# A change to a kernel

A Trainium2 kernel in raw Bass. Each change is traced through the code before it is run; then its result is given, and at the end why.

## The inputs

From the reference program:

~~~python
kernel_name = 'mk_lm_tower_d1_tok_ids768_r4_3c4454'
~~~

The reference program's inputs, by name, type and shape:

~~~text
x: int32 [2, 2048]
L0_tok_color_W: float32 [4, 64]
L0_tok_shape_W: float32 [4, 64]
L0_tok_quantity_W: float32 [4, 64]
L0_tok_special_W: float32 [6, 192]
L0_attn_norm1_w: float32 [192]
L0_attn_in_proj_w: float32 [192, 920]
L0_attn_conv_w: float32 [512, 4]
L0_attn_conv_b: float32 [512]
L0_attn_dt_bias: float32 [24]
L0_attn_A_log: float32 [24]
L0_attn_D: float32 [24]
L0_attn_out_proj_w: float32 [384, 192]
L0_attn_norm2_w: float32 [192]
L0_attn_w_gate: float32 [192, 768]
L0_attn_w_up: float32 [192, 768]
L0_attn_w_down: float32 [768, 192]
L0_ffn_gate_weight: float32 [8, 192]
L0_ffn_gate_bias: float32 [8]
L0_ffn_w1: float32 [8, 128, 192]
L0_ffn_w2: float32 [8, 192, 128]
L0_ffn_w3: float32 [8, 128, 192]
L0_ffn_sw1: float32 [128, 192]
L0_ffn_sw2: float32 [192, 128]
L0_ffn_sw3: float32 [128, 192]
~~~

## The kernel

This version passes the check below. Parts that the changes do not touch are left out, as marked.

~~~python
from contextlib import ExitStack
import concourse.bass as bass
from concourse import mybir
ALU = mybir.AluOpType
ACT = mybir.ActivationFunctionType
AX_X = mybir.AxisListType.X
F32 = mybir.dt.float32
F16 = mybir.dt.float16
BF16 = mybir.dt.bfloat16
I32 = mybir.dt.int32
NB = 2
L = 2048
Q = 128
NC = L // Q
D = 192
DH, DT = 128, D - 128
V = 70
DI = 384
NH, HD = 24, 16
NS = 64
KC = 4
NM = (DI + 2 * NS) // 128
DM = 768
# ... lines 24 to 30 stand in the diff
ZD = DI + NH
COL_X = ZD
COL_G = COL_X + NM * 128
COL_U = COL_G + DM
COL_E = COL_U + DM
# ... lines 36 to 47 stand in the diff
FAR = -12000.0
EMB_SCALE = float(D) ** 0.5
PRE_V, FRONT_V, BACK_V = 3, 11, 23
PRE_P, DECAY_P = 1, 7
def later(c):
    return not (isinstance(c, int) and c == 0)
class Steps:
    def __init__(self, per):
        self.per, self.n = per, 0
    def start(self):
        self.n = 0
    def next(self, c):
        self.n += 1
        return c * self.per + self.n
    def reached(self, c):
        return c * self.per + self.n
def program(nc, tokens, position, vocab_ids, table, weights, norms, conv_w, conv_b, shared_rows, d_skip, w_out, w_down,
            w2, identity, lower_ones, head_rows, pair_rows, spread_rows, out):
    with ExitStack() as ctx:
        def sb(name, shape, dt=F32):
            return ctx.enter_context(nc.sbuf_tensor(name, shape, dt))
        def sem(name):
            return ctx.enter_context(nc.semaphore(name))
# ... lines 71 to 85 left out
        at = 2 * NH + NE
# ... lines 87 to 90 left out
        dsk = sb("dsk", [128, KT])
        spread16 = sb("spread16", [128, KT, 2, 128], F16)
        wo = sb("wo", [128, DI // 128, D])
        wd = sb("wd", [128, NF, D])
        w2t = sb("w2t", [128, NE + 1, D])
        idf = sb("idf", [128, 128])
# ... lines 97 to 102 stand in the diff
        mrows, prows = pairs_of[:, 0], pairs_of[:, 1]
        mhalf = sb("mhalf", [128, 2])
# ... lines 105 to 119 left out
        xs = sb("xs", [128, NM, NB, Q])
# ... lines 121 to 125 left out
        dl = sb("dl", [128, NB, NH])
        dt_ = sb("dt_", [128, NB, NH])
        ap_ = sb("ap_", [128, NB, NH])
        ag_ = sb("ag_", [128, NB, NH])
        ac_ = sb("ac_", [128, NB, NH])
        am_ = sb("am_", [128, NB, NH])
# ... lines 132 to 152 stand in the diff
        ss = sb("ss", [128, NB])
        vv = sb("vv", [128, NB])
        rm = sb("rm", [128, NB])
        vn = sb("vn", [128, NB, D])
        v_h = sb("v_h", [128, 2, NB * Q], F16)
        v_l = sb("v_l", [128, NB * Q], F16)
# ... lines 159 to 186 left out
        NHH = 4
        hh = w_raw[:, 0:NHH * NB * Q].rearrange("p (s t) -> p s t", s=NHH)
        NWT = 3
        at = NHH * NB * Q
# ... lines 191 to 194 left out
        sums = nc.dram_tensor("sums", (NB, 2, 64, Q), F16, kind="Internal").ap()
        bank = [ctx.enter_context(nc.psum_tensor(f"bank{i}", [128, 512], F32)) for i in range(8)]
        p_pair = bank[0:2]
        p_out = bank[2:4]
        p_misc, p_d0, p_d1, p_y = bank[4:8]
        p_d = (p_d0, p_d1)
        in_first, in_small, in_w, in_late = sem("in_first"), sem("in_small"), sem("in_w"), sem("in_late")
        setup_v, setup_a, setup_p = sem("setup_v"), sem("setup_a"), sem("setup_p")
# ... lines 203 to 220 left out
        cum_done, eend_ready = sem("cum_done"), sem("eend_ready")
        cumx_done = [sem(f"cumx_done{i}") for i in range(2)]
        ecx_ready = [sem(f"ecx_ready{i}") for i in range(2)]
        g_done, gm_ready, bt_ready = sem("g_done"), sem("gm_ready"), sem("bt_ready")
        xt_done = [sem(f"xt_done{b}") for b in range(NB)]
        lj_high, lj_ready = sem("lj_high"), sem("lj_ready")
        xd_ready = [sem(f"xd_ready{b}") for b in range(NB)]
        xk_ready = sem("xk_ready")
        ri_in, sums_out = sem("ri_in"), sem("sums_out")
        NR = NB * NQ
# ... lines 231 to 238 stand in the diff
        sn_done = [sem(f"sn_done{b}") for b in range(NB)]
        s_decayed = [sem(f"s_decayed{b}") for b in range(NB)]
        s_ready = [sem(f"s_ready{b}") for b in range(NB)]
        y_sum = [sem(f"y_sum{b}") for b in range(NB)]
# ... lines 243 to 262 left out
        def settle(eng):
            eng.sem_inc(passed, 1)
# ... lines 265 to 274 left out
        def _(sp):
            def load_weights():
# ... lines 277 to 279 left out
                sp.dma_start(wt_raw[DT:128, part], weights[DH:D, part]).then_inc(in_w, 16)
                sp.dma_start(nrm[:], norms).then_inc(in_w, 16)
            def load_small():
# ... lines 283 to 286 left out
                for dst, src in small:
                    sp.dma_start(dst, src).then_inc(in_small, 16)
            def load(c):
                if later(c):
                    sp.wait_ge(onehot_ready, c)
                settle(sp)
                sp.dma_start(tok[:], tokens[:, bass.ds(c * Q, Q)].partition_broadcast(V)).then_inc(tokens_in, 16)
                if later(c):
                    sp.wait_ge(h0_ready, c)
                settle(sp)
                sp.dma_start(pos[:], position[bass.ds(c * Q, Q), :]).then_inc(position_in, 16)
            def sums_in_rows(c):
                if not later(c):
                    sp.wait_ge(setup_v, SETUP_V)
                sp.wait_ge(lj_ready, c + 1)
                settle(sp)
                sp.dma_start(sums.rearrange("b f r i -> r b f i"), lj[0:64]).then_inc(sums_out, 16)
                sp.wait_ge(sums_out, c * 16 + 16)
                settle(sp)
                if later(c):
                    sp.wait_ge(d_done, c * NR)
# ... lines 308 to 315 stand in the diff
                sp.dma_start(out[:, bass.ds(c * Q, Q), :].rearrange("b t d -> t b d"), acc[:]).then_inc(out_written, 16)
            def body(p, f, b):
# ... lines 318 to 325 left out
            sp.dma_start(ids[:], vocab_ids).then_inc(in_first, 16)
            sp.dma_start(tab[:], table).then_inc(in_first, 16)
            load(0)
            sp.dma_start(idf[:], identity).then_inc(in_first, 16)
# ... lines 330 to 332 left out
            sp.dma_start(w_raw[:, rest], weights[0:DH, rest]).then_inc(in_late, 16)
            sp.dma_start(wt_raw[0:DT, rest], weights[DH:D, rest]).then_inc(in_late, 16)
            sp.dma_start(wt_raw[DT:128, rest], weights[DH:D, rest]).then_inc(in_late, 16)
            sp.dma_start(wo[:], w_out).then_inc(in_late, 16)
            sp.dma_start(wd[:], w_down).then_inc(in_late, 16)
            sp.dma_start(w2t[:], w2).then_inc(in_late, 16)
            run(sp, body)
            sp.wait_ge(out_written, 16 * NC)
        @block.gpsimd
        def _(pool):
            pool.memset(mhalf[:], -0.5).then_inc(setup_p, 1)
            pool.memset(state[:], 0.0).then_inc(setup_p, 1)
            pool.memset(xr[:, :, :, 0:KC - 1], 0.0).then_inc(setup_p, 1)
            pool.memset(ones16[:], 1.0).then_inc(setup_p, 1)
            pool.memset(xd[:], 0.0).then_inc(setup_p, 1)
# ... lines 348 to 351 left out
            def rsqrt(c, ready, src, scale, bias, mid, dst, chain, steps, k, done):
                pool.wait_ge(ready, c + 1)
                settle(pool)
                pool.tensor_scalar(mid, src, scale, bias, ALU.mult, ALU.add).then_inc(chain, 1)
                pool.wait_ge(chain, c * steps + k)
                pool.tensor_tensor(dst, mid, mhalf[:], ALU.pow).then_inc(done, 1)
            def pre(c):
                rsqrt(c, stat_ready, mv[:, :, 1], 1.0 + 1e-6, 1e-11, var0[:], r0[:], pre_p, PRE_P, 1, r0_ready)
            def keep(c):
# ... lines 361 to 363 left out
                settle(pool)
                pool.tensor_copy(h0[:], h0_next[:]).then_inc(h0_copied, 1)
            def halo(c):
# ... lines 367 to 389 stand in the diff
            def gate(c, b):
                pool.wait_ge(y_sum[b], c + 1)
                pool.wait_ge(zs_ready[0], c + 1)
                pool.wait_ge(zs_ready[1], c + 1)
                pool.tensor_tensor(y[:, b], y[:, b], zs[:, :, b, :], ALU.mult).then_inc(y_ready[b], 1)
            def mixed(c):
                pool.wait_ge(back_a, c * 2 + 2)
                settle(pool)
                pool.tensor_scalar(vv[:], ss[:], 1.0 / D, 1e-6, ALU.mult, ALU.add).then_inc(back_p, 1)
                pool.wait_ge(back_p, c + 1)
                pool.tensor_tensor(rm[:], vv[:], mhalf[:], ALU.pow).then_inc(rm_ready, 1)
# ... lines 401 to 403 left out
            def steps_decay(c):
                decay_steps.start()
                pool.wait_ge(dl_ready, c + 1)
                if later(c):
                    pool.wait_ge(xd_ready[1], c)
                    pool.wait_ge(cum_done, c)
                pool.wait_ge(am_ready, c + 1)
                pool.tensor_tensor(dt_[:], am_[:], dl[:], ALU.add).then_inc(decay_p, 1)
                pool.wait_ge(decay_p, decay_steps.next(c))
                pool.tensor_tensor(ap_[:], dt_[:], aexp[:].unsqueeze(1).to_broadcast([128, NB, NH]), ALU.mult).then_inc(decay_p, 1)
                pool.wait_ge(decay_p, decay_steps.next(c))
                settle(pool)
                pool.tensor_scalar(ag_[:], ap_[:], DEAD, ROUND, ALU.min, ALU.add).then_inc(decay_p, 1)
# ... lines 417 to 420 left out
                pool.tensor_scalar(pa[:, :, 0:2, 0:HF], halves(ag_), ROUND, None, ALU.subtract).then_inc(decay_p, 1)
                pool.wait_ge(decay_p, decay_steps.next(c))
                pool.tensor_tensor(halves(ar_), halves(ac_), pa[:, :, 0:2, 0:HF], ALU.subtract).then_inc(decay_p, 1)
                pool.wait_ge(decay_p, decay_steps.next(c))
                settle(pool)
                pool.tensor_copy(pa[:, :, 0:2, 16:16 + HF], halves(ar_)).then_inc(decay_p, 1)
# ... lines 427 to 430 left out
            def experts(c, p):
                for e in range(NP):
                    pool.wait_ge(weighed, c * NP + e + 1)
                    if e == 0:
# ... lines 435 to 438 left out
                        pool.tensor_tensor(acc[:], wt_out[:, 0], h1[:], ALU.add).then_inc(acc_done, 1)
                    else:
                        pool.wait_ge(acc_done, c * NP + e)
                        pool.tensor_tensor(acc[:], acc[:], wt_out[:, e % NWT], ALU.add).then_inc(acc_done, 1)
                    if p is not None:
                        if e == 3:
                            halo(p)
            def norm2(b):
# ... lines 447 to 452 stand in the diff
                if f is not None:
                    decayed(f, 0)
                    keep(f)
                    gate(f, 0)
# ... lines 457 to 462 stand in the diff
                if f is not None:
                    decayed(f, 1)
# ... lines 465 to 474 left out
        def _(act):
# ... lines 476 to 554 left out
            def operands(c):
                act.wait_ge(cum_done, c + 1)
                if later(c):
                    act.wait_ge(d_done, c * NR)
                    act.wait_ge(sums_out, c * 16)
                for f in range(2):
                    ins = act.copy(lj[0:32, :, f, :], p_misc[32 * f:32 * (f + 1), 0:NB * Q].rearrange("p (b i) -> p b i", b=NB))
                ins.then_inc(lj_high, 1)
            def decays(c):
                act.wait_ge(lj_ready, c + 1)
# ... lines 565 to 571 stand in the diff
                    if later(c):
                        act.wait_ge(t1_ready[1], c)
                    act.activation(ecx[:, t], p_d[i][:, 0:(t.stop - t.start) * NB * Q]
                                   .rearrange("p (k b t) -> p k b t", b=NB, t=Q), ACT.Exp, scale=-1.0)\
                        .then_inc(ecx_ready[i], 1)
            def scan(c, b, between):
                for q in range(NQ):
                    if q in between:
                        between[q]()
                    r = b * NQ + q
                    act.wait_ge(d_done, c * NR + r + 1)
                    if later(c) or r - NER + 1 > 0:
                        act.wait_ge(m_ready, c * NR + r - NER + 1)
                    act.activation(er[:, r % NER], p_d[r % 2][:].rearrange("p (h i) -> p h i", h=HG), ACT.Exp)\
                        .then_inc(e_ready, 1)
            def mixed(c):
                act.wait_ge(m_out, c + 1)
                if later(c):
                    act.wait_ge(rm_ready, c)
                for b in range(NB):
                    if later(c):
                        act.wait_ge(back_a, c * 2)
                    act.activation(junk[:, b, :], p_out[0][:, b * D:(b + 1) * D], ACT.Square, accum_out=ss[:, b:b + 1])\
                        .then_inc(back_a, 1)
            def mixed_norm(c):
                act.wait_ge(rm_ready, c + 1)
                if later(c):
                    act.wait_ge(vt_done, c)
                for b in range(NB):
                    ins = act.activation(vn[:, b, :], p_out[0][:, b * D:(b + 1) * D], ACT.Copy, scale=rm[:, b:b + 1])
                ins.then_inc(vn_ready, 1)
# ... lines 603 to 664 left out
                split(b, vt_done, p_out[1], v_h, (gu_done, NF), v_hi_ready, v_hi_tail)
            def split_x(b):
# ... lines 667 to 673 stand in the diff
                if b is not None:
                    split_v(b)
# ... lines 676 to 705 left out
        def _(ve):
            pre_steps, front_steps, back_steps = Steps(PRE_V), Steps(FRONT_V), Steps(BACK_V)
            setup_steps = Steps(0)
            def setup_table():
                ve.wait_ge(in_first, 48)
                ve.tensor_scalar(tab_rest[:, 0, :], tab[:], EMB_SCALE, None, ALU.mult).then_inc(setup_v, 1)
                ve.wait_ge(setup_v, setup_steps.next(0))
                ve.tensor_copy(tab3[:, 0, :], tab_rest[:, 0, :]).then_inc(setup_v, 1)
                ve.wait_ge(setup_v, setup_steps.next(0))
                ve.tensor_tensor(tab_rest[:, 1, :], tab_rest[:, 0, :], tab3[:, 0, :], ALU.subtract).then_inc(setup_v, 1)
                ve.wait_ge(setup_v, setup_steps.next(0))
                ve.tensor_copy(tab3[:, 1, :], tab_rest[:, 1, :]).then_inc(setup_v, 1)
                ve.wait_ge(setup_v, setup_steps.next(0))
                ve.tensor_tensor(tab3[:, 2, :], tab_rest[:, 1, :], tab3[:, 1, :], ALU.subtract).then_inc(setup_v, 1)
                ve.wait_ge(setup_v, setup_steps.next(0))
            def setup_first():
                ve.wait_ge(in_small, 16 * N_SMALL)
                ve.wait_ge(setup_p, SETUP_P)
                ve.tensor_copy(spread16[0:64].rearrange('r k f c -> r k (f c)'), spread).then_inc(setup_v, 1)
# ... lines 725 to 737 stand in the diff
                ve.scalar_tensor_tensor(w_lo[:, 0:COL_G], w_raw[:, 0:COL_G], nrm[:, 0:1], w_hi[:, 0:COL_G],
                                        ALU.mult, ALU.subtract).then_inc(w_in_lo, 1)
                ve.scalar_tensor_tensor(wt_lo[:, 0:COL_G], wt_raw[:, 0:COL_G], nrm[:, 1:2], wt_hi[:, 0:COL_G],
# ... lines 741 to 748 stand in the diff
                ve.wait_ge(w_rest_hi, part + 1)
                m, x = slice(COL_G, COL_E), slice(COL_E, COLS)
                if part == 0:
                    ve.scalar_tensor_tensor(w_lo[:, m], w_raw[:, m], nrm[:, 2:3], w_hi[:, m],
                                            ALU.mult, ALU.subtract).then_inc(w_rest_lo, 1)
                elif part == 1:
                    ve.scalar_tensor_tensor(wt_lo[:, m], wt_raw[:, m], nrm[:, 3:4], wt_hi[:, m],
                                            ALU.mult, ALU.subtract).then_inc(w_rest_lo, 1)
# ... lines 757 to 800 left out
            def convolve_tap(c, m, k):
# ... lines 802 to 807 left out
                last = m == NM - 1 and k == KC - 1
                ve.scalar_tensor_tensor(xa[:, m], xr[:, m, :, k:k + Q], cw_[:, m, k:k + 1], xa[:, m], ALU.mult, ALU.add)\
                    .then_inc(xa_ready if last else front_v, 1)
# ... lines 811 to 814 left out
            def steps_dt(c):
                ve.wait_ge(dt_done, c + 1)
                if later(c):
                    ve.wait_ge(pab_ready, c)
                ve.tensor_tensor(dx[:], p_out[0][:, DT_AT:DT_AT + NB * NH].rearrange("p (b h) -> p b h", b=NB),
                                 dtb.unsqueeze(1).to_broadcast([128, NB, NH]), ALU.add).then_inc(dx_ready, 1)
                ve.wait_ge(dx_ready, c + 1)
                ve.scalar_tensor_tensor(dn[:], dx[:], -1.0, dx[:], ALU.mult, ALU.min).then_inc(dn_ready, 1)
# ... lines 823 to 830 stand in the diff
                    ve.wait_ge(d_done, c * NR)
                    ve.wait_ge(sums_out, c * 16)
                for f in range(2):
                    ins = ve.tensor_tensor(lj[32:64, :, f, :], p_misc[32 * f:32 * (f + 1), 0:NB * Q]
                                           .rearrange("p (b i) -> p b i", b=NB), lj[0:32, :, f, :], ALU.subtract)
                ins.then_inc(lj_ready, 1)
            def scaled_x(c, b):
                ve.wait_ge(xt_done[b], c + 1)
                ve.wait_ge(pab_ready, c + 1)
                if later(c):
                    ve.wait_ge(xw_ready[b], c)
                    ve.wait_ge(yq_done, c * NR)
                blocks = xd[:, b].rearrange("p (g o) (s d) -> p g (o s) d", o=2, s=2)[:, :, 0:4:3, :]
                ve.tensor_tensor(blocks, p_d[b][:, 0:DI].rearrange("p (g o d) -> p g o d", o=2, d=HD),
                                 dt_[:, b, :].rearrange("p (g o) -> p g o", o=2).unsqueeze(3)
                                 .to_broadcast([128, NH // 2, 2, HD]), ALU.mult).then_inc(xd_ready[b], 1)
            def scan(c, b, between):
                for q in range(NQ):
                    r = b * NQ + q
                    ve.wait_ge(e_ready, c * NR + r + 1)
                    if q == 0:
                        ve.wait_ge(gm_ready, c + 1)
# ... lines 853 to 870 stand in the diff
                if later(c):
                    ve.wait_ge(m_out, c)
                ve.tensor_tensor(y[:, b], p_y[:, 0:DI].rearrange("p (k i) -> p k i", k=KT), t1[:, b], ALU.add)\
                    .then_inc(y_sum[b], 1)
            def new_state(c, b):
                ve.wait_ge(sn_done[b], c + 1)
                ve.wait_ge(s_decayed[b], c + 1)
                ve.tensor_tensor(state[NS:128, b, :], state[NS:128, b, :], p_misc[NS:128, 0:DI], ALU.add).then_inc(s_ready[b], 1)
            def mixed(c):
                ve.wait_ge(vn_ready, c + 1)
                ve.wait_ge(h0_copied, c + 1)
                if later(c):
                    ve.wait_ge(h1_ready, c)
                ve.tensor_tensor(hm[:], p_out[0][:, 0:NB * D].rearrange("p (b d) -> p b d", b=NB), h0[:], ALU.add)\
                    .then_inc(hm_ready, 1)
# ... lines 886 to 918 left out
            def norm2(c):
                second_input(c)
                norm2_stats(c)
            def norm2_apply(c):
                ve.wait_ge(r2_ready, c + 1)
                if later(c):
                    ve.wait_ge(xnt_done, c)
                for b in range(NB):
                    ins = ve.tensor_scalar(xn[:, b, :], h1[:, b, :], mv2[:, b, 0:1], r2[:, b:b + 1], ALU.subtract, ALU.mult)
                ins.then_inc(xn_ready, 1)
# ... lines 929 to 1033 left out
            def body(p, f, b):
                def mixed_and_tokens():
                    if p is not None:
# ... lines 1037 to 1043 stand in the diff
                    split_v(b)
                else:
                    pre_onehot(p)
# ... lines 1047 to 1051 left out
                else:
                    pre_norm(p)
                    pre_apply(p)
                    if not later(p):
# ... lines 1056 to 1063 stand in the diff
                    norm2_apply(b)
                if b is not None:
# ... lines 1066 to 1099 left out
        def _(pe):
            def split_products(out_, cols, hi, lo, toks, weights_first):
                parts = ((w_hi[:, cols], hi[:, 0, toks]), (wt_hi[:, cols], hi[:, 1, toks]), (w_hi[:, cols], lo[:, toks]),
# ... lines 1103 to 1145 left out
            def project_in_x(c):
                pe.wait_ge(u_hi_ready, c + 1)
                pe.wait_ge(u_hi_tail, c + 1)
                pe.wait_ge(u_lo_ready, c + 1)
                pe.wait_ge(u_lo_tail, c + 1)
                if later(c):
                    pe.wait_ge(e_ready, c * NR)
                settle(pe)
                for i in range(2):
                    for j in range(2):
                        col = COL_X + (2 * i + j) * 128
                        ins = split_products(p_d[i][:, j * NB * Q:(j + 1) * NB * Q], slice(col, col + 128),
                                             u_h, u_l, slice(0, NB * Q), True)
                    ins.then_inc(x_done[i], 1)
            def project_in_z(c):
                if later(c):
                    pe.wait_ge(y_sum[1], c)
                    pe.wait_ge(s_ready[1], c)
# ... lines 1164 to 1170 left out
            def scan_operands(c):
# ... lines 1172 to 1178 left out
                for b in range(NB):
                    for m in range(KT):
                        ins = pe.transpose(p_d[b][:, m * 128:(m + 1) * 128], xs[:, m, b, :], idf[:])
                    ins.then_inc(xt_done[b], 1)
                for b in range(NB):
                    pe.matmul(p_y[:, b * Q:(b + 1) * Q], bc[:, b, :], xs[:, KT, b, :], start=True, stop=True)
                for b in range(NB):
                    ins = pe.transpose(p_y[:, 256 + b * 128:256 + (b + 1) * 128], bc[:, b, :], idf[:])
# ... lines 1187 to 1193 stand in the diff
                settle(pe)
                for b in range(NB):
                    for i, part in enumerate((pa, pb)):
                        pe.matmul(p_misc[:, b * Q:(b + 1) * Q], part[:, b].rearrange("p f r -> p (f r)"), upper16[:],
                                  start=(i == 0), stop=(i == 1))
                o = p_misc[:, 256:256 + NB * NH]
                pe.matmul(o, ones16[:], pa[:, :, 0:2, 0:HF], start=True, stop=False)
                pe.matmul(o, ones16[:], pa[:, :, 0:2, 16:16 + HF], start=False, stop=False)
                pe.matmul(o, ones16[:], pb[:, :, 0:2, 16:16 + HF], start=False, stop=True)
# ... lines 1203 to 1209 stand in the diff
                pe.wait_ge(xd_ready[1], c + 1)
                settle(pe)
                for k, halves in enumerate(((0,), (0, 1), (1,))):
                    for f in halves:
                        ins = pe.matmul(p_d[k // 2][:, k % 2 * NB * Q:(k % 2 + 1) * NB * Q], spread16[:, k, f, :],
                                        lj[:, :, f, :], start=(f == halves[0]), stop=(f == halves[-1]))
                    if k >= 1:
# ... lines 1217 to 1260 stand in the diff
                    pe.wait_ge(u_lo_tail, p + 1)
                if b == 1:
                    pe.wait_ge(s_ready[0], c + 1)
# ... lines 1264 to 1272 stand in the diff
                pe.wait_ge(t1_ready[b], c + 1)
                settle(pe)
                pe.matmul(p_misc[:, 0:DI], bt[:, b, :], xw[:, b, :], start=True, stop=True).then_inc(sn_done[b], 1)
# ... lines 1276 to 1288 left out
            def turn_v(c):
                pe.wait_ge(vn_ready, c + 1)
                if later(c):
                    pe.wait_ge(out_sum, c * 2)
                transpose_channels(p_out[1], vn, vt_done)
# ... lines 1294 to 1331 left out
            def experts(c, p):
# ... lines 1333 to 1354 left out
                for e in range(NX):
# ... lines 1356 to 1359 left out
                    o, col = p_pair[e % 2], COL_E + e * 2 * NI
                    split_products(o[:, 0:NB * Q], slice(col, col + NI), x_h, x_l, slice(0, NB * Q), True)
                    split_products(o[:, NB * Q:2 * NB * Q], slice(col + NI, col + 2 * NI), x_h, x_l,
                                   slice(0, NB * Q), True).then_inc(h13_done, 1)
# ... lines 1364 to 1372 left out
                        if e == 7:
                            sums_on_channels(p)
# ... lines 1375 to 1391 stand in the diff
                    pre_embed(p)
                    pre_turn(p)
                def tokens_steps_and_turn():
                    if p is not None:
# ... lines 1396 to 1408 stand in the diff
                    experts(b, p)
                elif p is not None:
                    project_in_z(p)
                    running_sums(p)
                    scan_operands(p)
                    sums_on_channels(p)
# ... lines 1415 to 1421 stand in the diff
           L0_attn_out_proj_w, L0_attn_norm2_w, L0_attn_w_gate, L0_attn_w_up, L0_attn_w_down, L0_ffn_gate_weight,
           L0_ffn_gate_bias, L0_ffn_w1, L0_ffn_w2, L0_ffn_w3, L0_ffn_sw1, L0_ffn_sw2, L0_ffn_sw3):
    import numpy as np
    import concourse.bacc as bacc
    from concourse.bass_utils import run_bass_kernel_spmd
    f32 = np.float32
# ... lines 1428 to 1430 left out
    head_rows = np.zeros((64, HF), f32)
    for g in range(4):
        for h in range(HF):
            head_rows[16 * g + h, h] = 1.0
    spread_rows = np.zeros((64, KT, 2, 128), f32)
    for channel in range(DI):
# ... lines 1437 to 1443 stand in the diff
                      for part in (n[0:DH], np.concatenate([n[DH:D], n[DH:D]]))], axis=1)
    ids = np.arange(64)
    features = np.concatenate([L0_tok_color_W[ids // 16], L0_tok_shape_W[ids % 16 // 4], L0_tok_quantity_W[ids % 4]],
                              axis=1)
    z, xbc, dt = np.split(np.asarray(L0_attn_in_proj_w), [DI, 2 * DI + 2 * NS], axis=1)
    columns = [z, dt, xbc, L0_attn_w_gate, L0_attn_w_up, np.transpose(L0_ffn_sw1), np.transpose(L0_ffn_sw3)]
# ... lines 1450 to 1470 left out
    for name, a in arrays.items():
        arrays[name] = a = np.ascontiguousarray(a)
        args.append(nc.dram_tensor(name, a.shape, mybir.dt.from_np(a.dtype), kind="ExternalInput").ap())
    args.append(nc.dram_tensor("out", (NB, L, D), F32, kind="ExternalOutput").ap())
# ... lines 1475 to 1477 left out
~~~

## The check

Each version is built for the chip and then run in the instruction-level simulator with its race detector on. The run must end, and the outputs must be finite and agree with the reference within bounds. A version can fail by a data race, a semaphore race, a deadlock, NaN or inf, wrong values, a read of memory that it has not written, or a refusal by the build. The simulator fills memory that was never written with NaN and refuses most reads of bytes that still belong to an earlier tile. The race detector takes semaphore waits and drains, with what follows from them, as order. Queue order serves between TensorE's matmuls and transposes, except in the row-tile case below; on another engine it does not order a compute instruction's write after an earlier compute instruction's read, whatever the distance. It also counts as data races, when nothing orders them, two engines on one PSUM bank and 32-partition quadrant, reads included; two matmuls from different row tiles of one tiling mode into one bank and quadrant; and two Pool instructions in which different Q7 cores both read or both write the same 16 partitions, the cores being counted from each operand's start partition. A wait on an engine's compute instruction covers its earlier compute instructions. Most reads of SBUF or PSUM bytes last written under another tensor's name are refused, padding included.

## Change 1, to the kernel above

~~~diff
--- before.py
+++ after.py
@@ -24,7 +24,8 @@
 NF = DM // 128
 NE, NI = 8, 128
 NG, GE = 4, 2
-HG = 4
+HG = 8
+QB = Q // 2
 DT_AT = 64
 NQ = NH // HG
 KT = DI // 128
@@ -36,12 +37,13 @@
 COL_R = COL_E + (NE + 1) * 2 * NI
 COLS = COL_R + NE
 HF = NH // 2
-UNITS = ((0, 2, 4, 6), (1, 3, 5, 7), (8, 10, 9, 11), (12, 14, 13, 15), (16, 18, 20, 22), (17, 19, 21, 23))
-assert sorted(h for unit in UNITS for h in unit) == list(range(NH)) and len(UNITS) == NQ
-def unit_heads(q):
-    heads = sorted(UNITS[q])
-    step = heads[1] - heads[0]
-    return heads, step
+def unit_parts(q):
+    parts = []
+    for f in range(2):
+        heads = range(max(q * HG, f * HF), min((q + 1) * HG, (f + 1) * HF))
+        if len(heads):
+            parts.append((f, heads[0] - f * HF, heads[0] - q * HG, len(heads)))
+    return parts
 STEP = 1.0 / 16
 ROUND = 1.5 * 2.0 ** 23 * STEP
 DEAD = 88.0
@@ -97,6 +99,8 @@
         upper = sb("upper", [128, 128])
         upper16 = sb("upper16", [128, 128], F16)
         after16 = sb("after16", [128, 128], F16)
+        ones_first = sb("ones_first", [128, 128], F16)
+        after_first = sb("after_first", [128, 128], F16)
         ones16 = sb("ones16", [128, 128], F16)
         hrows = sb("hrows", [NS, HF])
         pairs_of = sb("pairs_of", [128, 2, Q])
@@ -132,21 +136,24 @@
         ar_ = sb("ar_", [128, NB, NH])
         pa = sb("pa", [128, NB, 4, 32], F16)
         pb = sb("pb", [128, NB, 4, 32], F16)
-        ends = sb("ends", [128, 2, NB, NH])
-        eend, wend = ends[:, 0], ends[:, 1]
+        ends = sb("ends", [128, 4, NB, NH])
+        eend, wend, emid, wmid = (ends[:, k] for k in range(4))
         ecx = sb("ecx", [128, KT, NB, Q])
         lj = sb("lj", [128, NB, 2, 128], F16)
-        ri = sb("ri", [128, NB, 2, HF, Q], F16)
-        gm = sb("gm", [128, NB, Q])
+        ri = sb("ri", [128, NB, 2, HF, QB], F16)
+        gd = sb("gd", [128, NB, QB])
+        gx = sb("gx", [128, NB, QB])
         bt = sb("bt", [128, NB, 128])
         xd = sb("xd", [128, NB, NH, 2 * HD])
         xk = sb("xk", [128, KT, NB, Q])
         xw = sb("xw", [128, NB, DI])
+        xm = sb("xm", [128, NB, DI])
         NER = 4
-        er = sb("er", [128, NER, HG, Q])
-        mr = sb("mr", [128, NER, HG, Q])
+        er = sb("er", [128, NER, HG, QB])
+        mr = sb("mr", [128, NER, HG, QB])
         t1 = sb("t1", [128, NB, KT, Q])
         state = sb("state", [128, NB, DI])
+        middle = sb("middle", [128, NB, DI])
         y = sb("y", [128, NB, KT, Q])
         hm = sb("hm", [128, NB, D])
         junk = sb("junk", [128, NB, D], BF16)
@@ -231,8 +238,10 @@
         d_done = sem("d_done")
         e_ready = sem("e_ready")
         m_ready = sem("m_ready")
-        yq_done = sem("yq_done")
+        yh_done, yq_done = sem("yh_done"), sem("yq_done")
         xw_ready = [sem(f"xw_ready{b}") for b in range(NB)]
+        xm_ready = [sem(f"xm_ready{b}") for b in range(NB)]
+        s_middle = [sem(f"s_middle{b}") for b in range(NB)]
         yi_done = [sem(f"yi_done{b}") for b in range(NB)]
         t1_ready = [sem(f"t1_ready{b}") for b in range(NB)]
         t1_sum = [sem(f"t1_sum{b}") for b in range(NB)]
@@ -308,8 +317,11 @@
                 settle(sp)
                 for b in range(NB):
                     for f in range(2):
-                        sp.dma_start(ri[HF:HF + 4, b, f, :, :],
-                                     sums[b, f].rearrange("(g r) i -> g r i", g=4)[:, 0:HF, :]).then_inc(ri_in, 16)
+                        for half in range(2):
+                            row = 16 * half + HF
+                            sp.dma_start(ri[row:row + 4, b, f, :, :],
+                                         sums[b, f].rearrange("(g r) i -> g r i", g=4)
+                                         [:, 0:HF, half * QB:(half + 1) * QB]).then_inc(ri_in, 16)
             def store(c):
                 sp.wait_ge(out_sum, c * 2 + 2)
                 settle(sp)
@@ -367,23 +379,36 @@
                 pool.wait_ge(xa_ready, c + 1)
                 settle(pool)
                 pool.tensor_copy(xr[:, :, :, 0:KC - 1], xr[:, :, :, Q:Q + KC - 1]).then_inc(halo_kept, 1)
+            def weighted(c, b, dst, weights):
+                blocks = xd[:, b].rearrange("p (g o) (s d) -> p g (o s) d", o=2, s=2)[:, :, 0:4:3, :]
+                return pool.tensor_tensor(dst[:, b].rearrange("p (g o d) -> p g o d", o=2, d=HD), blocks,
+                                          weights[:, b, :].rearrange("p (g o) -> p g o", o=2).unsqueeze(3)
+                                          .to_broadcast([128, NH // 2, 2, HD]), ALU.mult)
+            def scaled_state(b, dst, factor):
+                return pool.tensor_tensor(dst[:, b, :].rearrange("n (h p) -> n h p", h=NH),
+                                          state[:, b, :].rearrange("n (h p) -> n h p", h=NH),
+                                          factor[:, b, :].unsqueeze(2).to_broadcast([128, NH, HD]), ALU.mult)
+            def to_middle(c, b):
+                pool.wait_ge(eend_ready, c + 1)
+                if later(c):
+                    pool.wait_ge(s_ready[b], c)
+                    pool.wait_ge(yi_done[b], c)
+                settle(pool)
+                scaled_state(b, middle, emid).then_inc(s_middle[b], 1)
+                pool.wait_ge(xd_ready[b], c + 1)
+                weighted(c, b, xm, wmid).then_inc(xm_ready[b], 1)
             def weighted_x(c, b):
                 pool.wait_ge(eend_ready, c + 1)
                 pool.wait_ge(xd_ready[b], c + 1)
                 if later(c):
                     pool.wait_ge(sn_done[b], c)
-                blocks = xd[:, b].rearrange("p (g o) (s d) -> p g (o s) d", o=2, s=2)[:, :, 0:4:3, :]
-                pool.tensor_tensor(xw[:, b].rearrange("p (g o d) -> p g o d", o=2, d=HD), blocks,
-                                   wend[:, b, :].rearrange("p (g o) -> p g o", o=2).unsqueeze(3)
-                                   .to_broadcast([128, NH // 2, 2, HD]), ALU.mult).then_inc(xw_ready[b], 1)
+                weighted(c, b, xw, wend).then_inc(xw_ready[b], 1)
             def decayed(c, b):
                 pool.wait_ge(eend_ready, c + 1)
                 pool.wait_ge(yi_done[b], c + 1)
                 if later(c):
                     pool.wait_ge(s_ready[b], c)
-                sv_ = state[:, b, :].rearrange("n (h p) -> n h p", h=NH)
-                pool.tensor_tensor(sv_, sv_, eend[:, b, :].unsqueeze(2).to_broadcast([128, NH, HD]), ALU.mult)\
-                    .then_inc(s_decayed[b], 1)
+                scaled_state(b, state, eend).then_inc(s_decayed[b], 1)
                 pool.wait_ge(t1_ready[b], c + 1)
                 pool.wait_ge(xk_ready, c + 1)
                 pool.tensor_tensor(t1[:, b], t1[:, b], xk[:, :, b, :], ALU.add).then_inc(t1_sum[b], 1)
@@ -447,6 +472,7 @@
                 rsqrt(b, stat2_ready, mv2[:, :, 1], 1.0, 1e-5, var2[:], r2[:], front_p, 1, 1, r2_ready)
             def body(p, f, b):
                 if f is not None:
+                    to_middle(f, 0)
                     weighted_x(f, 0)
                 if b is not None:
                     mixed(b)
@@ -457,6 +483,7 @@
                 if p is not None:
                     pre(p)
                 if f is not None:
+                    to_middle(f, 1)
                     weighted_x(f, 1)
                 if b is not None:
                     norm2(b)
@@ -565,7 +592,7 @@
                 if later(c):
                     act.wait_ge(s_decayed[1], c)
                     act.wait_ge(xw_ready[1], c)
-                act.activation(ends[:], p_misc[:, 256:256 + 2 * NB * NH].rearrange("p (k b h) -> p k b h", k=2, b=NB),
+                act.activation(ends[:], p_misc[:, 256:256 + 4 * NB * NH].rearrange("p (k b h) -> p k b h", k=4, b=NB),
                                ACT.Exp, scale=-1.0).then_inc(eend_ready, 1)
                 for i, t in ((0, slice(0, 2)), (1, slice(2, KT))):
                     act.wait_ge(cumx_done[i], c + 1)
@@ -667,7 +694,9 @@
                 split(b, xnt_done, p_out[1], x_h, (h13_done, NX), x_hi_ready, x_hi_tail)
             def body(p, f, b):
                 if f is not None:
-                    scan(f, 0, {} if b is None else {2: lambda: mixed(b), 4: lambda: mixed_norm(b)})
+                    scan(f, 0, {} if b is None else {2: lambda: mixed(b)})
+                    if b is not None:
+                        mixed_norm(b)
                 elif b is not None:
                     mixed(b)
                     mixed_norm(b)
@@ -725,13 +754,27 @@
                 ve.wait_ge(setup_v, setup_steps.next(0))
                 ve.tensor_copy(upper16[:], upper[:]).then_inc(setup_v, 1)
                 ve.wait_ge(setup_v, setup_steps.next(0))
+                ve.memset(upper16[0:QB, QB:Q], 0.0).then_inc(setup_v, 1)
+                ve.wait_ge(setup_v, setup_steps.next(0))
                 ve.tensor_scalar(after16[:], upper[:], -1.0, 1.0, ALU.mult, ALU.add).then_inc(setup_v, 1)
                 ve.wait_ge(setup_v, setup_steps.next(0))
+                ve.tensor_scalar(after_first[0:QB], upper[0:QB], -1.0, 1.0, ALU.mult, ALU.add).then_inc(setup_v, 1)
+                ve.wait_ge(setup_v, setup_steps.next(0))
+                ve.memset(after_first[QB:Q], 0.0).then_inc(setup_v, 1)
+                ve.wait_ge(setup_v, setup_steps.next(0))
+                ve.memset(ones_first[0:QB], 1.0).then_inc(setup_v, 1)
+                ve.wait_ge(setup_v, setup_steps.next(0))
+                ve.memset(ones_first[QB:Q], 0.0).then_inc(setup_v, 1)
+                ve.wait_ge(setup_v, setup_steps.next(0))
+                ve.memset(gx[QB:Q], 0.0).then_inc(setup_v, 1)
+                ve.wait_ge(setup_v, setup_steps.next(0))
                 ve.memset(pa[:], 0.0).then_inc(setup_v, 1)
                 ve.wait_ge(setup_v, setup_steps.next(0))
                 ve.memset(pb[:], 0.0).then_inc(setup_v, 1)
                 ve.wait_ge(setup_v, setup_steps.next(0))
                 ve.memset(pa[0:1, :, 0:2, HF:HF + 4], -1.0).then_inc(setup_v, 1)
+                ve.wait_ge(setup_v, setup_steps.next(0))
+                ve.memset(pa[QB:QB + 1, :, 0:2, 16 + HF:32], -1.0).then_inc(setup_v, 1)
                 ve.wait_ge(setup_v, setup_steps.next(0))
                 ve.wait_ge(in_w, 64)
                 ve.wait_ge(w_in_hi, 2)
@@ -741,8 +784,8 @@
                                         ALU.mult, ALU.subtract).then_inc(w_in_lo, 1)
             def setup_exponents(b):
                 for f in range(2):
-                    ve.tensor_copy(ri[0:64, b, f], hrows[:].unsqueeze(2).to_broadcast([64, HF, Q])).then_inc(setup_v, 1)
-                    ve.tensor_copy(ri[64:128, b, f], mrows[64:128, :].unsqueeze(1).to_broadcast([64, HF, Q])).then_inc(setup_v, 1)
+                    ve.tensor_copy(ri[0:64, b, f], hrows[:].unsqueeze(2).to_broadcast([64, HF, QB])).then_inc(setup_v, 1)
+                    ve.tensor_copy(ri[64:128, b, f], mrows[64:128, 0:QB].unsqueeze(1).to_broadcast([64, HF, QB])).then_inc(setup_v, 1)
                     ve.tensor_copy(lj[64:128, b, f], prows[64:128, :]).then_inc(setup_v, 1)
             def setup_rest(part):
                 ve.wait_ge(in_late, 96)
@@ -823,8 +866,13 @@
                 ve.tensor_scalar(am_[:], dx[:], 0.0, None, ALU.max).then_inc(am_ready, 1)
             def masked_g(c):
                 ve.wait_ge(bt_ready, c + 1)
-                ve.tensor_tensor(gm[:], p_y[:, 0:NB * Q].rearrange("p (b i) -> p b i", b=NB),
-                                 upper[:].unsqueeze(1).to_broadcast([128, NB, Q]), ALU.mult).then_inc(gm_ready, 1)
+                if later(c):
+                    ve.wait_ge(yi_done[1], c)
+                g = p_y[:, 0:NB * Q].rearrange("p (b i) -> p b i", b=NB)
+                for half in (slice(0, QB), slice(QB, Q)):
+                    ve.tensor_tensor(gd[half], g[half, :, half], upper[half, half].unsqueeze(1).to_broadcast([QB, NB, QB]),
+                                     ALU.mult)
+                ve.tensor_copy(gx[0:QB], g[0:QB, :, QB:Q]).then_inc(gm_ready, 1)
             def operands(c):
                 ve.wait_ge(lj_high, c + 1)
                 if later(c):
@@ -853,18 +901,18 @@
                     if later(c) or r - NER + 1 > 0:
                         ve.wait_ge(yq_done, c * NR + r - NER + 1)
                     ve.scalar_tensor_tensor(mr[:, r % NER], er[:, r % NER], 1.0,
-                                            gm[:, b, :].unsqueeze(1).to_broadcast([128, HG, Q]), ALU.min, ALU.mult)\
+                                            gd[:, b, :].unsqueeze(1).to_broadcast([128, HG, QB]), ALU.min, ALU.mult)\
                         .then_inc(m_ready, 1)
                     if q in between:
                         between[q]()
-                    if q == (2, 5)[b]:
-                        ve.wait_ge(yi_done[b], c + 1)
-                        ve.wait_ge(ecx_ready[0], c + 1)
-                        ve.wait_ge(ecx_ready[1], c + 1)
-                        if later(c):
-                            ve.wait_ge(y_sum[b], c)
-                        ve.tensor_tensor(t1[:, b], p_misc[:, 0:DI].rearrange("p (k i) -> p k i", k=KT), ecx[:, :, b, :],
-                                         ALU.mult).then_inc(t1_ready[b], 1)
+            def from_state(c, b):
+                ve.wait_ge(yi_done[b], c + 1)
+                ve.wait_ge(ecx_ready[0], c + 1)
+                ve.wait_ge(ecx_ready[1], c + 1)
+                if later(c):
+                    ve.wait_ge(y_sum[b], c)
+                ve.tensor_tensor(t1[:, b], p_misc[:, 0:DI].rearrange("p (k i) -> p k i", k=KT), ecx[:, :, b, :],
+                                 ALU.mult).then_inc(t1_ready[b], 1)
             def scanned(c, b):
                 ve.wait_ge(t1_sum[b], c + 1)
                 ve.wait_ge(yq_done, c * NR + (b + 1) * NQ)
@@ -1037,7 +1085,10 @@
                         pre_onehot(p)
                     mixed(b)
                 if f is not None:
-                    scan(f, 0, {} if b is None else {3: mixed_and_tokens})
+                    scan(f, 0, {})
+                    from_state(f, 0)
+                    if b is not None:
+                        mixed_and_tokens()
                 elif b is not None:
                     mixed(b)
                 if b is not None:
@@ -1056,8 +1107,12 @@
                         setup_first()
                     pre_split(p)
                 if f is not None:
-                    scan(f, 1, {} if b is None else {1: lambda: norm2(b), 3: lambda: norm2_apply(b),
-                                                     4: lambda: None if p is None else steps_dt(p)})
+                    scan(f, 1, {} if b is None else {1: lambda: norm2(b)})
+                    if b is not None:
+                        norm2_apply(b)
+                        if p is not None:
+                            steps_dt(p)
+                    from_state(f, 1)
                 elif b is not None:
                     second_input(b)
                     norm2_stats(b)
@@ -1187,7 +1242,7 @@
                 ins.then_inc(g_done, 1)
             def running_sums(c):
                 if not later(c):
-                    pe.wait_ge(setup_v, 11)
+                    pe.wait_ge(setup_v, 18)
                     pe.wait_ge(setup_p, SETUP_P)
                 pe.wait_ge(pab_ready, c + 1)
                 pe.wait_ge(zs_ready[1], c + 1)
@@ -1203,7 +1258,13 @@
                 o = p_misc[:, 256 + NB * NH:256 + 2 * NB * NH]
                 pe.matmul(o, after16[:], pa[:, :, 0:2, 0:HF], start=True, stop=False)
                 pe.matmul(o, after16[:], pa[:, :, 0:2, 16:16 + HF], start=False, stop=False)
-                pe.matmul(o, after16[:], pb[:, :, 0:2, 16:16 + HF], start=False, stop=True).then_inc(cum_done, 1)
+                pe.matmul(o, after16[:], pb[:, :, 0:2, 16:16 + HF], start=False, stop=True)
+                for k, of in enumerate((ones_first, after_first), 2):
+                    o = p_misc[:, 256 + k * NB * NH:256 + (k + 1) * NB * NH]
+                    pe.matmul(o, of[:], pa[:, :, 0:2, 0:HF], start=True, stop=False)
+                    pe.matmul(o, of[:], pa[:, :, 0:2, 16:16 + HF], start=False, stop=False)
+                    ins = pe.matmul(o, of[:], pb[:, :, 0:2, 16:16 + HF], start=False, stop=True)
+                ins.then_inc(cum_done, 1)
             def sums_on_channels(c):
                 pe.wait_ge(lj_ready, c + 1)
                 pe.wait_ge(xd_ready[0], c + 1)
@@ -1217,44 +1278,59 @@
                         ins.then_inc(cumx_done[k - 1], 1)
             def exponents(c, r):
                 b, q = divmod(r, NQ)
-                f = q // (NQ // 2)
                 if r == 0 and not later(c):
                     pe.wait_ge(setup_v, SETUP_V)
                 if r == 0:
-                    pe.wait_ge(ri_in, c * 64 + 64)
+                    pe.wait_ge(ri_in, c * 128 + 128)
                 if r < 2:
                     pe.wait_ge(ecx_ready[r], c + 1)
                 else:
                     pe.wait_ge(e_ready, c * NR + r - 1)
-                heads, step = unit_heads(q)
-                of = slice(heads[0] - f * HF, heads[-1] - f * HF + 1, step)
-                pe.matmul(p_d[r % 2][:].rearrange("p (h i) -> p h i", h=HG), lj[:, b, f, :], ri[:, b, f, of, :],
-                          start=True, stop=True).then_inc(d_done, 1)
-            def scan(c, b, between, p=None):
+                exponent = p_d[r % 2][:].rearrange("p (h i) -> p h i", h=HG)
+                for f, first, at, n in unit_parts(q):
+                    ins = pe.matmul(exponent[:, at:at + n], lj[:, b, f, :], ri[:, b, f, first:first + n, :], start=True, stop=True)
+                ins.then_inc(d_done, 1)
+            def masked_products(c, units, half, place):
+                pe.wait_ge(m_ready, c * NR + units[-1] + 1)
+                if place == 1:
+                    pe.wait_ge(yh_done, c * 4 + (0, 2, 3, 5).index(units[0]) + 1)
+                settle(pe)
+                rows = slice(half * QB, (half + 1) * QB)
+                for r in units:
+                    b, q = divmod(r, NQ)
+                    for odd in range(2):
+                        for j in range(odd, HG, 2):
+                            row, col = j // 2 * 32, q * Q + half * QB
+                            ins = pe.matmul(p_y[row:row + 32, col:col + QB], xd[rows, b, q * HG + j, :],
+                                            mr[rows, r % NER, j, :], start=(odd == 0), stop=(odd == 1))
+                if place == 0:
+                    ins.then_inc(yh_done, 1)
+                else:
+                    ins.then_inc(yq_done, len(units))
+            def scan(c, b, between, last, p=None):
                 if b == 0:
                     pe.wait_ge(eend_ready, c + 1)
                     pe.wait_ge(gm_ready, c + 1)
                     pe.wait_ge(bt_ready, c + 1)
                 else:
                     pe.wait_ge(y_sum[0], c + 1)
-                for first in range(0, NQ, 2):
-                    for q in (first, first + 1):
-                        if b * NQ + q + 2 < NR:
-                            exponents(c, b * NQ + q + 2)
-                    for q in (first, first + 1):
-                        r = b * NQ + q
-                        pe.wait_ge(m_ready, c * NR + r + 1)
-                        heads, _ = unit_heads(q)
-                        for h in UNITS[q]:
-                            row = h * HD % 128 // 32 * 32
-                            k = h * HD // 128
-                            ins = pe.matmul(p_y[row:row + 32, k * Q:(k + 1) * Q], xd[:, b, h, :],
-                                            mr[:, r % NER, heads.index(h), :], start=(h % 2 == 0), stop=(h % 2 == 1))
-                        ins.then_inc(yq_done, 1)
-                    if first == 0:
-                        state_read(c, b, p)
-                    if first + 1 in between:
-                        between[first + 1]()
+                first = b * NQ
+                if b == 0:
+                    exponents(c, first + 2)
+                else:
+                    exponents(c, first + 1)
+                    exponents(c, first + 2)
+                masked_products(c, (first, first + 1), 0, 0)
+                state_read(c, b, p)
+                masked_products(c, (first, first + 1), 1, 1)
+                if b == 0:
+                    exponents(c, first + 3)
+                if between is not None:
+                    between()
+                masked_products(c, (first + 2,), 1, 0)
+                if last is not None:
+                    last()
+                masked_products(c, (first + 2,), 0, 1)
             def state_read(c, b, p):
                 if p is not None:
                     pe.wait_ge(u_lo_ready, p + 1)
@@ -1264,9 +1340,14 @@
                 if later(c):
                     pe.wait_ge(s_ready[b], c)
                 settle(pe)
+                pe.wait_ge(s_middle[b], c + 1)
+                pe.wait_ge(xm_ready[b], c + 1)
                 for k in range(KT):
-                    ins = pe.matmul(p_misc[:, k * Q:(k + 1) * Q], state[:, b, k * 128:(k + 1) * 128], xs[:, KT, b, :],
-                                    start=True, stop=True)
+                    of = slice(k * 128, (k + 1) * 128)
+                    pe.matmul(p_misc[:, k * Q:k * Q + QB], state[:, b, of], xs[:, KT, b, 0:QB], start=True, stop=True)
+                    o = p_misc[:, k * Q + QB:(k + 1) * Q]
+                    pe.matmul(o, middle[:, b, of], xs[:, KT, b, QB:Q], start=True, stop=False)
+                    ins = pe.matmul(o, xm[:, b, of], gx[:, b, :], start=False, stop=True)
                 ins.then_inc(yi_done[b], 1)
             def state_share(c, b):
                 pe.wait_ge(xw_ready[b], c + 1)
@@ -1375,17 +1456,15 @@
                 down(NX - 2)
                 down(NX - 1)
             def body(p, f, b):
+                if f is not None:
+                    exponents(f, 0)
+                    exponents(f, 1)
                 if b is not None:
                     project_out(b)
                 if f is not None:
-                    exponents(f, 0)
-                    exponents(f, 1)
-                if f is not None:
-                    scan(f, 0, {} if b is None else {3: lambda: turn_v(b)})
+                    scan(f, 0, None if b is None else lambda: turn_v(b), lambda: state_share(f, 0))
                 elif b is not None:
                     turn_v(b)
-                if f is not None:
-                    state_share(f, 0)
                 if b is not None:
                     swiglu(b, p)
                 else:
@@ -1396,13 +1475,14 @@
                         project_dt(p, b)
                     turn_x(b)
                 if f is not None:
-                    scan(f, 1, {} if b is None else {3: tokens_steps_and_turn}, p)
+                    scan(f, 1, None if b is None else tokens_steps_and_turn, None if p is None or b is None else lambda: project_in_x(p), p)
                 elif b is not None:
                     turn_x(b)
                 if p is not None:
                     if b is None:
                         project_dt(p, None)
-                    project_in_x(p)
+                    if f is None or b is None:
+                        project_in_x(p)
                 if f is not None:
                     state_share(f, 1)
                 if b is not None:
@@ -1415,7 +1495,7 @@
             pe.wait_ge(in_first, 48)
             run(pe, body)
 N_SMALL = 8
-SETUP_V = 11 + 6 * NB
+SETUP_V = 18 + 6 * NB
 SETUP_P = 8
 def kernel(x, L0_tok_color_W, L0_tok_shape_W, L0_tok_quantity_W, L0_tok_special_W, L0_attn_norm1_w,
            L0_attn_in_proj_w, L0_attn_conv_w, L0_attn_conv_b, L0_attn_dt_bias, L0_attn_A_log, L0_attn_D,
@@ -1437,7 +1517,7 @@
         half, head = divmod(channel // HD, HF)
         spread_rows[head::16, channel // 128, half, channel % 128] = 1.0
     token, pair = np.arange(Q)[None, :], np.arange(Q // 2)[:, None]
-    pair_rows = np.stack([np.where(token < 2 * pair, f32(FAR), f32(0)), token // 2 == pair], axis=1).astype(f32)
+    pair_rows = np.stack([np.where(token < 2 * (pair % (QB // 2)), f32(FAR), f32(0)), token // 2 == pair], axis=1).astype(f32)
     shared_rows = np.concatenate([L0_attn_dt_bias, L0_attn_A_log, L0_ffn_gate_bias,
                                   np.tril(np.ones((NE, NE), f32), -1).ravel(), np.tril(np.ones((NG, NG), f32), -1).ravel()])
     norms = np.stack([part for n in (np.asarray(L0_attn_norm1_w), np.asarray(L0_attn_norm2_w))
~~~

### Trace

1. The hunks in order.
   - Constants: HG=8, QB=64, so NQ=3 and NR=6. `unit_parts` replaces `UNITS`.
   - SBUF: adds `ones_first`, `after_first`, `gd`, `gx`, `xm`, `middle`. `ends` grows to 4 parts, `ri` is halved, and `er`/`mr` become [4, 8, 64].
   - Semaphores: adds `yh_done`, `xm_ready`, `s_middle`.
   - SP: eight `ri` DMAs a chunk.
   - Pool: adds `to_middle` and the helpers `weighted` and `scaled_state`.
   - ScalarE: four-part `ends`, and `mixed_norm` after the scan.
   - VectorE: seven more setup instructions, a split `masked_g`, and `from_state` out of the scan.
   - TensorE: more sums in `p_misc`, parts in `exponents`, half-row products into `p_y`, a three-product `state_read`, and a new body order.
   - Host: pair mask modulo 32.

2. Setup counts. The added increments are the `upper16` memset, two for `after_first`, two for `ones_first`, one for `gx` and one for `pa[QB:QB+1]`, which is 7. 11+7=18 matches `pe.wait_ge(setup_v, 18)` and `SETUP_V = 18 + 6 * NB`. Each is followed by its own step wait.

3. Are the local sums consistent? `upper16[0:64, 64:128]=0` makes the running sum restart at 64. The -1 of row 0 reaches `lj` rows 12:16 only for tokens 0..63. The -1 of row 64 reaches rows 28:32 (16+HF=28) only for tokens 64..127. The DMAs fill `ri` rows 12:16 with columns 0:64 and rows 28:32 with columns 64:128, shape [4,12,64] on both sides. The pool writes of `pa` cover 0:12 and 16:28, so the -1 entries survive. `hrows` is zero at rows 44:48 and 60:64. Consistent.

4. Mask: `lj` row 64+p marks tokens 2p and 2p+1. `ri` holds FAR where the local i < 2*(p%32), which is the local start of that pair. A later token inside one pair is handled by `ALU.min` with 1.0 and by the `upper[half, half]` factor in `gd`. Closed.

5. `ri_in`: 2*2*2 DMAs of 16 give 128, and `c * 128 + 128` waits for the full count. The rewrite waits `d_done, c * NR`; each unit increments `d_done` once, at its last part, so six a chunk. `unit_parts(1)` gives (0,8,0,4) and (1,0,4,4), disjoint columns 0:256 and 256:512 of one bank. The second start clears bits, not data, as the Trainium skill's PSUM page says, and neither part accumulates afterwards. Units 0 and 2 have one part of 8 heads.

6. Do the ring slots still work with NR=6 and NER=4? Slots by r are 0,1,2,3,0,1, and the next chunk restarts at 0. ScalarE at r=0 waits `m_ready` 6c-3, while slot 0 was last read by r=4, count 6c-1. The wait alone is too small; r=1 is short too (6c-2 against 6c). The other wait is `d_done, c*NR+1`. The matmul that raises it is issued after `masked_products((5,), ...)`, whose wait is `m_ready, c * NR + units[-1] + 1`, in full 6 for that chunk. Thus the `er` read of r=5 is ordered through TensorE. For `mr`, VectorE waits 6c-3, but its own `scanned` of the previous chunk waited `yq_done` for all six. The short counts are covered.

7. Units on TensorE: body issues 0 and 1, `scan` b=0 issues 2 and 3, b=1 issues 4 and 5. Unit 3 waits `e_ready` 2, unit 4 waits 3, unit 5 waits 4; bank r%2 is free each time. ScalarE r=3 needs unit 3, issued in b=0. No cycle.

8. Product placement: head q*8+j has channel block q and row j//2*32, as `row` and `q * Q` say. Even heads start in four distinct quadrants, and odd heads accumulate before any other start there. `mr` rows of one half carry only local columns of that half. Correct.

9. Row tiles: K=64 puts half 0 on partitions 0:64 and half 1 on 64:128, both writing `p_y` quadrants. Order in b=0: (0,1) half 0, then half 1 waits `yh_done` 1; (2) half 1, the same tile, then half 0 waits `yh_done` 2. In b=1: (3,4) half 0, half 1 waits 3, (5) half 1, half 0 waits 4. The tuple (0,2,3,5) gives those indices and four increments a chunk. A wait covers earlier matmuls. The next chunk's products start on half 0 again. `state_read` uses all rows and `p_misc`. No unordered pair.

10. `yq_done` rises by `len(units)`, 2, 1, 2, 1, six a chunk. Both halves are finished at that point, since it is raised at place 1. The Trainium skill's overview states 1 for compute semaphores; whether the builder objects to 2 is not shown. VectorE r=4 waits 1 and r=5 waits 2, both met by the first increment.

11. Second-half output: `middle` = state*exp(-first-half sum). `xm` = xd times the decay to the middle, rows 64..127 with weight 1 but `gx[QB:Q]` zero. The product `middle` plus `xm`·`gx`, scaled by the local `ecx`, is the wanted term. In `p_misc`, the start for columns 64:128 is followed at once by its accumulation. The new sums end at column 256+192=448. `ends` has the same order: full, after, first, after_first.

12. New buffers' hazards.
   - `middle`/`xm`: TensorE waits `s_middle` and `xm_ready`; the pool rewrite waits `yi_done[b], c`.
   - `state` at c=0: `eend_ready` follows `cum_done`, which follows `setup_p`.
   - The decay write of `state` after the `middle` read: `yi_done, c+1` follows `s_middle`.
   - `xd` rewrite: `xw_ready` covers the earlier `xm`.
   - `ends` rewrite: `xw_ready[1]` and `s_decayed[1]` cover the `emid`/`wmid` reads.
   - `gx` rewrite: `yi_done[1], c`. `gd` rewrite: `scanned` has waited all of `yq_done`, which follows every `m_ready`. The `gd` writes without increments are covered by `gm_ready` on the last copy, and VectorE waits it at q==0.

13. Bank sharing: VectorE's `from_state` reads `p_misc` after `yi_done`; the next TensorE write there is `state_share`, which waits `t1_ready[b]`. `state_read(1)` waits `s_ready[0]`. `project_in_x(p)` writes `p_d` after `e_ready, p*NR`, which is every exponential of f.

14. Deadlock, b=0. `turn_v` needs `vn_ready`. ScalarE gives it after r=2 and `rm_ready`; pool reaches `mixed` after `to_middle(f,0)`, which needs only older results. `state_share(f,0)` needs `t1_ready[0]`, given by VectorE after `m_ready` 3, which needs only unit 2, already issued. No cycle.

15. Deadlock, b=1. `state_read(f,1)` needs pool's `to_middle(f,1)`, after `gate(f,0)` and `pre(p)`. Those need VectorE work that precedes its scan of b=1. `turn_x(b)` needs `xn_ready`, after VectorE r=5; unit 5 is issued before. `steps_dt` needs `project_dt`, issued before `turn_x`. `from_state(f,1)` then serves `state_share(f,1)`. ScalarE's call of `scan` for b=1 is left out; its keys cannot be checked. On the printed lines no cycle closes.

16. Space: +3072 `xm`, +3072 `middle`, +512 masks, +384 `ends`, -6144 `ri`, `gm` unchanged in sum: +896 bytes. Small; the total cannot be formed.

17. Legality: operands start at partitions 0 or 64, outputs at 0/32/64/96, and VectorE's two inputs share a start. Pool touches no PSUM.

18. Weighing: no certain fault was found. The riskiest access is the reuse of `er` slots with six units over four slots, closed by `pe.wait_ge(m_ready, c * NR + units[-1] + 1)` ahead of the next `d_done`. The half-row products are closed by the `yh_done` wait. The residue is the unseen ScalarE scan call and the increment by 2. The forecast is a pass.

Verdict before the run: it passes the check (chance of passing: 77 in 100).

### Result

The version passed the check.

## Why change 1 passed

A near version failed with a data race:

~~~text
PsumBankConflict: PSUM bank conflict (core 0): PE WRITE(bank7) and the earlier PE WRITE(bank7) both use PSUM bank 7, partitions 0-31, and nothing orders them: the earlier instruction is PE instruction #94 and engine PE is only synchronized with PE instructions through #86. PSUM collision: two Tensor Engine matmuls from different row tiles (stationary operands at SBUF partitions 0 and 64, tiling mode 64x32) write the same PSUM bank quadrant (partitions 0-31 and 0-31) without ordering. The PE array runs different row tiles of one tiling mode concurrently; on trn2 this is NRT error 1004 (PSUM_COLLISION) at 4 or more fp32 columns per matmul and silently wrong sums at 1-2 columns.
[cut]
~~~

From that version to this one (the hunks that bear on the fault; 3 others are left out):

~~~diff
--- before.py
+++ after.py
@@ -239,5 +239,5 @@
         e_ready = sem("e_ready")
         m_ready = sem("m_ready")
-        yq_done = sem("yq_done")
+        yh_done, yq_done = sem("yh_done"), sem("yq_done")
         xw_ready = [sem(f"xw_ready{b}") for b in range(NB)]
         xm_ready = [sem(f"xm_ready{b}") for b in range(NB)]
@@ -1291,16 +1291,22 @@
                     ins = pe.matmul(exponent[:, at:at + n], lj[:, b, f, :], ri[:, b, f, first:first + n, :], start=True, stop=True)
                 ins.then_inc(d_done, 1)
-            def masked_products(c, r):
-                b, q = divmod(r, NQ)
-                pe.wait_ge(m_ready, c * NR + r + 1)
+            def masked_products(c, units, half, place):
+                pe.wait_ge(m_ready, c * NR + units[-1] + 1)
+                if place == 1:
+                    pe.wait_ge(yh_done, c * 4 + (0, 2, 3, 5).index(units[0]) + 1)
                 settle(pe)
-                for half in (slice(0, QB), slice(QB, Q)):
+                rows = slice(half * QB, (half + 1) * QB)
+                for r in units:
+                    b, q = divmod(r, NQ)
                     for odd in range(2):
                         for j in range(odd, HG, 2):
-                            row = j // 2 * 32
-                            ins = pe.matmul(p_y[row:row + 32, q * Q + half.start:q * Q + half.stop], xd[half, b, q * HG + j, :],
-                                            mr[half, r % NER, j, :], start=(odd == 0), stop=(odd == 1))
-                ins.then_inc(yq_done, 1)
-            def scan(c, b, between, p=None):
+                            row, col = j // 2 * 32, q * Q + half * QB
+                            ins = pe.matmul(p_y[row:row + 32, col:col + QB], xd[rows, b, q * HG + j, :],
+                                            mr[rows, r % NER, j, :], start=(odd == 0), stop=(odd == 1))
+                if place == 0:
+                    ins.then_inc(yh_done, 1)
+                else:
+                    ins.then_inc(yq_done, len(units))
+            def scan(c, b, between, last, p=None):
                 if b == 0:
                     pe.wait_ge(eend_ready, c + 1)
@@ -1315,12 +1321,15 @@
                     exponents(c, first + 1)
                     exponents(c, first + 2)
-                masked_products(c, first)
-                masked_products(c, first + 1)
+                masked_products(c, (first, first + 1), 0, 0)
                 state_read(c, b, p)
+                masked_products(c, (first, first + 1), 1, 1)
                 if b == 0:
                     exponents(c, first + 3)
                 if between is not None:
                     between()
-                masked_products(c, first + 2)
+                masked_products(c, (first + 2,), 1, 0)
+                if last is not None:
+                    last()
+                masked_products(c, (first + 2,), 0, 1)
             def state_read(c, b, p):
                 if p is not None:
~~~

The riskiest place is `p_y`, bank 7. The products of one unit now contract 64 rows at a time, so half 0 reads `xd` and `mr` at partitions 0:64 and half 1 at 64:128. Both write the same four quadrants, and different columns do not help. The message states the rule: matmuls from different row tiles of one tiling mode may run at once, so one bank and quadrant needs an order between them beyond the queue. The Trainium skill's PSUM page says the same.

The near version looped `for half in (slice(0, QB), slice(QB, Q))` inside one unit with no wait between the halves, and its run stopped at bank 7, partitions 0-31, with stationary operands at partitions 0 and 64. The pair is likely a half 0 and a half 1 product of one unit.

Here each call has a single half. The change of half sits at `place == 1`, behind `pe.wait_ge(yh_done, c * 4 + (0, 2, 3, 5).index(units[0]) + 1)`, which gives 4c+1 to 4c+4 against four increments a chunk. The sequence of halves is 0, 1, 1, 0 in each `scan`, so the joins between unit groups and between chunks keep the same row tile. `state_read` and `last()` are placed between the two halves of a unit group, so other work can stand ahead of those waits, while `between()` stands at the join of the two groups, where the half does not change; any time gain is not shown.

On a chip. No chip run of this version is shown, and a pass in the simulator leaves that open.

The trace in hindsight. The forecast was right. Step 9 decided it: the half order, the four `yh_done` values and the joins all recount correctly, and the near run confirms that risk.

Step 14 is false in "which needs only unit 2, already issued": `m_ready` 3 also needs ScalarE's exponential of r=2, and ScalarE first runs `2: lambda: mixed(b)`, which waits `m_out`. `project_out(b)` is issued earlier, so the conclusion stands, though the line that raises `m_out` is left out.

Step 15 rested on ScalarE's unprinted `scan` call for b=1. The pass settles that no deadlock arises there, and that step 10's increment by 2 is accepted by builder and simulator. Step 6's short ring counts (6c-3 against 6c-1, 6c-2 against 6c) are correct and covered as it says.

To carry over. When a TensorE contraction is split into partition halves that write one PSUM bank and quadrant, list the row tile of each successive matmul that writes there and require a wait or an explicit drain at every change of tile within one tiling mode, including joins between units and chunks.
